# A change to a kernel

A Trainium2 kernel in raw Bass. Each change is traced through the code before it is run; then its result is given, and at the end why.

## The inputs

From the reference program:

~~~python
kernel_name = 'mk_xattn_ffn_d1_seqx_r8_c3c947'
~~~

The reference program's inputs, by name, type and shape:

~~~text
x: float32 [16, 128, 256]
ctx_2048: float32 [16, 128, 256]
L0_xattn_time_decay: float32 [256]
L0_xattn_time_first: float32 [256]
L0_ffn_W1: float32 [1024, 256]
L0_ffn_W2: float32 [256, 1024]
~~~

## The kernel

This version passes the check below.

~~~python
from contextlib import ExitStack
import concourse.bass as bass
from concourse import mybir
P = 128
EPS = 1e-5
Q_SCALE = 0.1
Q_MAX = 32767.0
Q_MIN = -32768.0
ALU = mybir.AluOpType
ACT = mybir.ActivationFunctionType
F32 = mybir.dt.float32
I16 = mybir.dt.int16
U16 = mybir.dt.uint16
I32 = mybir.dt.int32
F16 = mybir.dt.float16
BF16 = mybir.dt.bfloat16
Z_SCALE = 2048.0
A_SCALE = 16.0
AX_X = mybir.AxisListType.X
def build_wkv_ffn(nc, x, ctx_v, time_decay, time_first, w1, w2, out):
    NB, T, C = x.shape
    F = w1.shape[0]
    CH = C // P
    FT = F // P
    SIZES = (2, 4, 4, 4, 2)
    G = len(SIZES)
    STARTS = [sum(SIZES[:g]) for g in range(G)]
    GB = max(SIZES)
    GT = GB * T
    assert T == P and GT == 512 and CH == 2 and w2.shape == (C, F) and sum(SIZES) == NB
    A_BUF = 4
    Q_BUF = 3
    LAG = 3
    POOL_HIGH = (0, 1, 2, 3, 4, 5, 6, 7)
    ACT_QUANT = (0, 1, 2, 3, 4, 5, 6, 7)
    def batches(g):
        return slice(STARTS[g], STARTS[g] + SIZES[g])
    def pair(tile, g):
        return tile[:, 0:2 * SIZES[g] * T]
    def as_steps(view):
        return view.rearrange("p (a b t) -> p a b t", a=2, t=T)
    def done_by(owned, n):
        return sum(m % FT in owned for m in range(n + 1))
    with ExitStack() as ctx:
        def sb(name, shape, dt=F32):
            return ctx.enter_context(nc.sbuf_tensor(name, shape, dt))
        def psum(name, shape):
            return ctx.enter_context(nc.psum_tensor(name, shape, F32))
        def sem(name):
            return ctx.enter_context(nc.semaphore(name))
        ident = sb("ident", [P, P])
        xs = sb("xs", [P, NB, C])
        ev_nat = sb("ev_nat", [P, NB, C])
        e_nat = sb("e_nat", [P, NB, C])
        w1_nat = sb("w1_nat", [P, FT, C])
        w2_nat = sb("w2_nat", [P, CH, F])
        w1T = sb("w1T", [P, CH, F])
        w2T = sb("w2T", [P, FT, C])
        w1Tb = sb("w1Tb", [P, CH, F], BF16)
        w2Tb = sb("w2Tb", [P, FT, C], BF16)
        low_bits = sb("low_bits", [P, 2])
        ones = sb("ones", [P, P])
        n_inexact = sb("n_inexact", [P, 1])
        inexact = sb("inexact", [1, 1], I32)
        out_scale = sb("out_scale", [P, 1])
        par = sb("par", [P, 2, CH])
        par_t = sb("par_t", [P, 3, CH])
        decay = sb("decay", [P, CH])
        em = sb("em", [P, CH])
        eu = sb("eu", [P, CH])
        keep = sb("keep", [P, 2 * GT])
        decay_row = sb("decay_row", [P, CH, 2 * GT])
        minus_half = sb("minus_half", [P, GB])
        st1 = sb("st1", [P, NB, 6])
        mv1 = sb("mv1", [P, NB, 2])
        ve1 = sb("ve1", [P, NB])
        rstd1 = sb("rstd1", [P, NB])
        nmr1 = sb("nmr1", [P, NB])
        st2 = sb("st2", [P, NB, 6])
        mv2 = sb("mv2", [P, NB, 2])
        ve2 = sb("ve2", [P, NB])
        rstd2 = sb("rstd2", [P, NB])
        state = [sb(f"state{h}", [P, 2 * GT]) for h in range(CH)]
        ee = [sb(f"ee{h}", [P, 2 * GT]) for h in range(CH)]
        num = sb("num", [P, CH * GT])
        den = sb("den", [P, CH * GT])
        log_den = sb("log_den", [P, CH * GT])
        rden = sb("rden", [P, CH * GT])
        newton = sb("newton", [P, CH * GT])
        y_neg = sb("y_neg", [P, CH * GT])
        z = sb("z", [P, GB, C])
        zT = [sb(f"zT{p}", [P, CH * GT]) for p in range(2)]
        zT_hi = [sb(f"zT_hi{p}", [P, CH * GT], F16) for p in range(2)]
        zT_lo = [sb(f"zT_lo{p}", [P, CH * GT], F16) for p in range(2)]
        hq = sb("hq", [P, Q_BUF, GT], I16)
        act = sb("act", [P, A_BUF, GT])
        act_hi = sb("act_hi", [P, A_BUF, GT], F16)
        act_lo = sb("act_lo", [P, A_BUF, GT], F16)
        out_sb = sb("out_sb", [P, 2, GB, C])
        ps_wkv = psum("ps_wkv", [P, 2 * GT])
        ps_yz = psum("ps_yz", [P, 2 * GT])
        ps_h = psum("ps_h", [P, 2, GT])
        ps_o = psum("ps_o", [P, GB, C])
        x_in = [sem(f"x_in{g}") for g in range(G)]
        v_in = [sem(f"v_in{g}") for g in range(G)]
        par_in = sem("par_in")
        w1_in = sem("w1_in")
        w2_in = sem("w2_in")
        out_done = [sem(f"out_done{p}") for p in range(2)]
        consts_filled = sem("consts_filled")
        ident_ready = sem("ident_ready")
        par_steps = sem("par_steps")
        signs_ready = sem("signs_ready")
        coeffs_ready = sem("coeffs_ready")
        decay_ready = sem("decay_ready")
        stats1 = sem("stats1")
        aggr1 = sem("aggr1")
        var1_ready = sem("var1_ready")
        rstd1_ready = sem("rstd1_ready")
        nmr1_ready = sem("nmr1_ready")
        e_ready = sem("e_ready")
        ev_ready = sem("ev_ready")
        wkv_turned = sem("wkv_turned")
        scanned = sem("scanned")
        ee_ready = sem("ee_ready")
        numden_ready = sem("numden_ready")
        log_ready = sem("log_ready")
        rden_ready = sem("rden_ready")
        newton_ready = sem("newton_ready")
        y_ready = sem("y_ready")
        y_turned = sem("y_turned")
        x1_ready = sem("x1_ready")
        stats2 = sem("stats2")
        aggr2 = sem("aggr2")
        var2_ready = sem("var2_ready")
        rstd2_ready = sem("rstd2_ready")
        z_ready = sem("z_ready")
        z_turned = sem("z_turned")
        zT_ready = sem("zT_ready")
        w_turned = sem("w_turned")
        w_copied = sem("w_copied")
        w_rounded = sem("w_rounded")
        bits_ready = sem("bits_ready")
        bits_summed = sem("bits_summed")
        inexact_ready = sem("inexact_ready")
        zT_hi_ready = sem("zT_hi_ready")
        zT_lo_ready = sem("zT_lo_ready")
        hi_by_pool = sem("hi_by_pool")
        hi_by_dve = sem("hi_by_dve")
        act_lo_ready = sem("act_lo_ready")
        h_ready = sem("h_ready")
        hq_by_dve = sem("hq_by_dve")
        hq_by_act = sem("hq_by_act")
        act_ready = sem("act_ready")
        act_used = sem("act_used")
        sum_ready = sem("sum_ready")
        def wkv_banks(g, h):
            return ps_yz if (g, h) == (0, 1) else ps_wkv
        V, S, PL, PE = nc.vector, nc.scalar, nc.gpsimd, nc.tensor
        ps_free = [ps_h[:, 0, :], ps_h[:, 1, :],
                   ps_o[:, 0:2, :].rearrange("p b c -> p (b c)"), ps_o[:, 2:4, :].rearrange("p b c -> p (b c)")]
        def weight_step(n):
            if n < 4:
                h, q = n // 2, n % 2
                src = [w1_nat[:, 4 * q + i, h * P:(h + 1) * P] for i in range(4)]
                return src, w1T[:, h, 4 * q * P:(4 * q + 4) * P]
            m = n - 4
            src = [w2_nat[:, d, (2 * m + i) * P:(2 * m + i + 1) * P] for i in range(2) for d in range(CH)]
            return src, w2T[:, 2 * m:2 * m + 2, :].rearrange("p f c -> p (f c)")
        block = ctx.enter_context(nc.Block())
        @block.sync
        def _(sp):
            for g in range(G):
                b = batches(g)
                sp.dma_start(xs[:, b, :], x[b].rearrange("b t c -> t b c")).then_inc(x_in[g], 16)
                if g == 0:
                    sp.dma_start(par[:, 0, :], time_decay.rearrange("(h p) -> p h", p=P),
                                 allow_slow_non_contiguous=True).then_inc(par_in, 16)
                    sp.dma_start(par[:, 1, :], time_first.rearrange("(h p) -> p h", p=P),
                                 allow_slow_non_contiguous=True).then_inc(par_in, 16)
                sp.dma_start(ev_nat[:, b, :], ctx_v[b].rearrange("b t c -> t b c")).then_inc(v_in[g], 16)
                if g == 0:
                    sp.dma_start(w1_nat[:], w1.rearrange("(f p) c -> p f c", p=P)).then_inc(w1_in, 16)
                    sp.dma_start(w2_nat[:], w2.rearrange("(d p) f -> p d f", p=P)).then_inc(w2_in, 16)
            for g in range(G):
                sp.wait_ge(sum_ready, g + 1)
                sp.dma_start(out[batches(g)].rearrange("b t c -> t b c"),
                             out_sb[:, g % 2, 0:SIZES[g]]).then_inc(out_done[g % 2], 16)
            for p in range(2):
                sp.wait_ge(out_done[p], 16 * len(range(p, G, 2)))
        @block.gpsimd
        def _(pool):
            PL.memset(ident[:], 0.0).then_inc(consts_filled, 1)
            PL.memset(minus_half[:], -0.5).then_inc(consts_filled, 1)
            PL.memset(ones[:], 1.0).then_inc(consts_filled, 1)
            pool.wait_ge(consts_filled, 3)
            PL.affine_select(out=ident[:], in_=ident[:], compare_op=ALU.not_equal, fill=1.0, base=0,
                             pattern=[[-1, P]], channel_multiplier=1).then_inc(ident_ready, 1)
            def root1(g):
                pool.wait_ge(var1_ready, g + 1)
                PL.tensor_tensor(rstd1[:, batches(g)], ve1[:, batches(g)], minus_half[:, 0:SIZES[g]],
                                 ALU.pow).then_inc(rstd1_ready, 1)
            def times_v(g):
                b = batches(g)
                pool.wait_ge(e_ready, g + 1)
                pool.wait_ge(v_in[g], 16)
                PL.tensor_tensor(ev_nat[:, b, :], e_nat[:, b, :], ev_nat[:, b, :], ALU.mult).then_inc(ev_ready, 1)
            def root2(g):
                pool.wait_ge(var2_ready, g + 1)
                PL.tensor_tensor(rstd2[:, batches(g)], ve2[:, batches(g)], minus_half[:, 0:SIZES[g]],
                                 ALU.pow).then_inc(rstd2_ready, 1)
            def round_weights():
                pool.wait_ge(w_copied, 4)
                PL.tensor_scalar(w1Tb[:], w1T[:], 1.0, 1.0, ALU.mult, ALU.mult).then_inc(w_rounded, 1)
                pool.wait_ge(w_copied, 8)
                PL.tensor_scalar(w2Tb[:], w2T[:], 1.0, 1.0, ALU.mult, ALU.mult).then_inc(w_rounded, 1)
            def z_high(g):
                pool.wait_ge(zT_ready, g + 1)
                if g >= 2:
                    pool.wait_ge(h_ready, FT * (g - 1))
                PL.tensor_scalar(pair(zT_hi[g % 2], g), pair(zT[g % 2], g), 1.0, 1.0,
                                 ALU.mult, ALU.mult).then_inc(zT_hi_ready, 1)
            def high_part(g, f):
                n = FT * g + f
                pool.wait_ge(act_ready, n + 1)
                if n >= A_BUF:
                    pool.wait_ge(act_used, n - A_BUF + 1)
                t = slice(0, SIZES[g] * T)
                PL.tensor_scalar(act_hi[:, n % A_BUF, t], act[:, n % A_BUF, t], A_SCALE, 1.0,
                                 ALU.mult, ALU.mult).then_inc(hi_by_pool, 1)
            root1(0)
            times_v(0)
            root1(1)
            times_v(1)
            root1(2)
            round_weights()
            root2(0)
            z_high(0)
            times_v(2)
            for g in range(G):
                for f in range(FT):
                    if f in POOL_HIGH:
                        high_part(g, f)
                    if g + 1 < G:
                        if f == 0:
                            root2(g + 1)
                        if f == 4:
                            z_high(g + 1)
                    if g + 3 < G:
                        if f == 3:
                            root1(g + 3)
                        if f == 7:
                            times_v(g + 3)
        @block.scalar
        def _(a):
            def coefficients():
                a.wait_ge(signs_ready, 3)
                S.activation(par_t[:, 0, :], par_t[:, 0, :], ACT.Exp).then_inc(par_steps, 1)
                a.wait_ge(par_steps, 1)
                S.activation(decay[:], par_t[:, 0, :], ACT.Exp, scale=-1.0).then_inc(coeffs_ready, 1)
                S.activation(em[:], par_t[:, 1, :], ACT.Exp, scale=-1.0).then_inc(coeffs_ready, 1)
                S.activation(eu[:], par_t[:, 2, :], ACT.Exp).then_inc(coeffs_ready, 1)
            def exp_k(g):
                a.wait_ge(nmr1_ready, g + 1)
                for b in range(STARTS[g], STARTS[g] + SIZES[g]):
                    last = S.activation(e_nat[:, b, :], xs[:, b, :], ACT.Exp,
                                        scale=rstd1[:, b:b + 1], bias=nmr1[:, b:b + 1])
                last.then_inc(e_ready, 1)
            def scaled_copy(g, h):
                a.wait_ge(scanned, CH * g + h + 1)
                if g == 0 and h == 0:
                    a.wait_ge(coeffs_ready, 3)
                if g >= 1:
                    a.wait_ge(numden_ready, CH * (g - 1) + h + 1)
                S.activation(pair(ee[h], g), pair(wkv_banks(g, h), g), ACT.Copy,
                             scale=eu[:, h:h + 1]).then_inc(ee_ready, 1)
            def reciprocal_guess(g):
                a.wait_ge(numden_ready, CH * (g + 1))
                S.activation(pair(log_den, g), pair(den, g), ACT.Ln).then_inc(log_ready, 1)
                a.wait_ge(log_ready, g + 1)
                if g >= 1:
                    a.wait_ge(newton_ready, 2 * g)
                S.activation(pair(rden, g), pair(log_den, g), ACT.Exp, scale=-1.0).then_inc(rden_ready, 1)
            def weights(n):
                a.wait_ge(w_turned, n + 1)
                S.activation(weight_step(n)[1], ps_free[n % 4], ACT.Copy).then_inc(w_copied, 1)
            def copy_z(g):
                a.wait_ge(z_turned, g + 1)
                if g >= 2:
                    a.wait_ge(h_ready, FT * (g - 1))
                S.activation(pair(zT[g % 2], g), pair(ps_yz, g), ACT.Copy,
                             scale=Z_SCALE).then_inc(zT_ready, 1)
            def quantise(g, f):
                n = FT * g + f
                a.wait_ge(h_ready, n + 1)
                if n >= Q_BUF:
                    a.wait_ge(act_ready, n - Q_BUF + 1)
                t = slice(0, SIZES[g] * T)
                S.activation(hq[:, n % Q_BUF, t], ps_h[:, n % 2, t], ACT.Identity,
                             scale=1.0 / (Q_SCALE * Z_SCALE)).then_inc(hq_by_act, 1)
            def gelu(g, f):
                n = FT * g + f
                if f in ACT_QUANT:
                    a.wait_ge(hq_by_act, done_by(ACT_QUANT, n))
                else:
                    a.wait_ge(hq_by_dve, n + 1 - done_by(ACT_QUANT, n))
                if n >= A_BUF:
                    a.wait_ge(act_used, n - A_BUF + 1)
                t = slice(0, SIZES[g] * T)
                S.activation(act[:, n % A_BUF, t], hq[:, n % Q_BUF, t], ACT.Gelu_apprx_tanh,
                             scale=Q_SCALE).then_inc(act_ready, 1)
            S.preload_act_table_set("natural_log_exp_and_others")
            coefficients()
            exp_k(0)
            exp_k(1)
            scaled_copy(0, 0)
            scaled_copy(0, 1)
            for n in range(4):
                weights(n)
            reciprocal_guess(0)
            for n in range(4, 8):
                weights(n)
            scaled_copy(1, 0)
            exp_k(2)
            copy_z(0)
            scaled_copy(1, 1)
            reciprocal_guess(1)
            for g in range(G):
                for f in range(FT):
                    if f in ACT_QUANT:
                        quantise(g, f)
                    if f >= 1:
                        gelu(g, f - 1)
                    if g + 2 < G:
                        if f == 2:
                            scaled_copy(g + 2, 0)
                        if f == 4:
                            scaled_copy(g + 2, 1)
                        if f == 6:
                            S.preload_act_table_set("natural_log_exp_and_others")
                            reciprocal_guess(g + 2)
                            if g + 3 < G:
                                exp_k(g + 3)
                    if g + 1 < G and f == 4:
                        copy_z(g + 1)
                gelu(g, FT - 1)
        @block.vector
        def _(v):
            def statistics(g, source_ready, source_count, st, mv, ve, stats, aggr, var_ready):
                v.wait_ge(source_ready, source_count)
                for b in range(STARTS[g], STARTS[g] + SIZES[g]):
                    last = V.bn_stats(st[:, b, :], xs[:, b, :])
                last.then_inc(stats, 1)
                v.wait_ge(stats, g + 1)
                for b in range(STARTS[g], STARTS[g] + SIZES[g]):
                    last = V.bn_aggr(mv[:, b, :], st[:, b, :])
                last.then_inc(aggr, 1)
                v.wait_ge(aggr, g + 1)
                V.tensor_scalar(ve[:, batches(g)], mv[:, batches(g), 1], EPS, None,
                                ALU.add).then_inc(var_ready, 1)
            def statistics1(g):
                statistics(g, x_in[g], 16, st1, mv1, ve1, stats1, aggr1, var1_ready)
            def statistics2(g):
                statistics(g, x1_ready, g + 1, st2, mv2, ve2, stats2, aggr2, var2_ready)
            def shift1(g):
                b = batches(g)
                v.wait_ge(rstd1_ready, g + 1)
                V.scalar_tensor_tensor(out=nmr1[:, b], in0=mv1[:, b, 0], scalar=-1.0, in1=rstd1[:, b],
                                       op0=ALU.mult, op1=ALU.mult).then_inc(nmr1_ready, 1)
            def signs():
                v.wait_ge(par_in, 32)
                V.tensor_scalar(par_t[:, 0, :], par[:, 0, :], 30.0, None, ALU.min).then_inc(signs_ready, 1)
                V.tensor_scalar(par_t[:, 1, :], par[:, 1, :], 0.0, None, ALU.max).then_inc(signs_ready, 1)
                V.tensor_scalar(par_t[:, 2, :], par[:, 1, :], 0.0, None, ALU.min).then_inc(signs_ready, 1)
            def decay_rows():
                V.memset(keep[:], 1.0).then_inc(decay_ready, 1)
                v.wait_ge(decay_ready, 1)
                V.memset(keep[:].rearrange("p (n t) -> p n t", t=T)[:, :, 0:1], 0.0).then_inc(decay_ready, 1)
                v.wait_ge(decay_ready, 2)
                v.wait_ge(coeffs_ready, 3)
                for h in range(CH):
                    V.tensor_scalar(decay_row[:, h, :], keep[:], decay[:, h:h + 1], None,
                                    ALU.mult).then_inc(decay_ready, 1)
                v.wait_ge(decay_ready, 4)
            def look_at_weights():
                for k, (w, arrived) in enumerate(((w1_nat, w1_in), (w2_nat, w2_in))):
                    v.wait_ge(arrived, 16)
                    halves = w[:].rearrange("p a b -> p (a b)").bitcast(U16).rearrange("p (n e) -> p n e", e=2)
                    V.tensor_reduce(low_bits[:, k:k + 1], halves[:, :, 0], AX_X,
                                    ALU.max).then_inc(bits_ready, 1)
            def judge_weights():
                v.wait_ge(bits_summed, 1)
                V.tensor_reduce(n_inexact[:], ps_free[0][:, 0:2], AX_X, ALU.add).then_inc(inexact_ready, 1)
                v.wait_ge(inexact_ready, 1)
                V.tensor_copy(inexact[:], n_inexact[0:1, :]).then_inc(inexact_ready, 1)
                V.tensor_scalar(out_scale[:], n_inexact[:], 0.0, 1.0 - 1.0 / A_SCALE,
                                ALU.is_gt, ALU.mult).then_inc(inexact_ready, 1)
                v.wait_ge(inexact_ready, 3)
                V.tensor_scalar(out_scale[:], out_scale[:], 1.0 / A_SCALE, None,
                                ALU.add).then_inc(inexact_ready, 1)
                v.wait_ge(inexact_ready, 4)
            def scan(g, h):
                v.wait_ge(wkv_turned, CH * g + h + 1)
                V.tensor_tensor_scan(pair(state[h], g), pair(decay_row[:, h, :], g),
                                     pair(wkv_banks(g, h), g), 0.0,
                                     ALU.mult, ALU.add).then_inc(scanned, 1)
            def combine(g, h):
                v.wait_ge(scanned, CH * g + h + 1)
                v.wait_ge(ee_ready, CH * g + h + 1)
                past, own = as_steps(pair(state[h], g)), as_steps(pair(ee[h], g))
                for a, t in enumerate((num, den)):
                    to = as_steps(pair(t, g))[:, h]
                    V.scalar_tensor_tensor(out=to[:, :, 1:T], in0=past[:, a, :, 0:T - 1],
                                           scalar=em[:, h:h + 1], in1=own[:, a, :, 1:T],
                                           op0=ALU.mult, op1=ALU.add)
                    last = V.scalar_tensor_tensor(out=to[:, :, 0], in0=past[:, a, :, 0],
                                                  scalar=em[:, h:h + 1], in1=own[:, a, :, 0],
                                                  op0=ALU.mult, op1=ALU.add)
                last.then_inc(numden_ready, 1)
            def newton_step(g):
                v.wait_ge(rden_ready, g + 1)
                V.tensor_tensor(pair(newton, g), pair(den, g), pair(rden, g),
                                ALU.mult).then_inc(newton_ready, 1)
                v.wait_ge(newton_ready, 2 * g + 1)
                V.scalar_tensor_tensor(out=pair(newton, g), in0=pair(newton, g), scalar=2.0,
                                       in1=pair(rden, g), op0=ALU.subtract,
                                       op1=ALU.mult).then_inc(newton_ready, 1)
            def divide(g):
                v.wait_ge(newton_ready, 2 * g + 2)
                if g >= 1:
                    v.wait_ge(y_turned, g)
                V.tensor_tensor(pair(y_neg, g), pair(num, g), pair(newton, g),
                                ALU.mult).then_inc(y_ready, 1)
            def add_attention(g):
                own = xs[:, batches(g), :].rearrange("p b c -> p (b c)")
                v.wait_ge(y_turned, g + 1)
                V.tensor_tensor(own, own, pair(ps_yz, g), ALU.subtract).then_inc(x1_ready, 1)
            def normalise2(g):
                v.wait_ge(rstd2_ready, g + 1)
                if g >= 1:
                    v.wait_ge(z_turned, g)
                for i in range(SIZES[g]):
                    b = STARTS[g] + i
                    last = V.tensor_scalar(z[:, i, :], xs[:, b, :], mv2[:, b, 0:1], rstd2[:, b:b + 1],
                                           ALU.subtract, ALU.mult)
                last.then_inc(z_ready, 1)
            def z_low(g):
                v.wait_ge(zT_hi_ready, g + 1)
                if g >= 2:
                    v.wait_ge(h_ready, FT * (g - 1))
                V.tensor_tensor(pair(zT_lo[g % 2], g), pair(zT[g % 2], g), pair(zT_hi[g % 2], g),
                                ALU.subtract).then_inc(zT_lo_ready, 1)
            def quantise(g, f):
                n = FT * g + f
                v.wait_ge(h_ready, n + 1)
                if n >= Q_BUF:
                    v.wait_ge(act_ready, n - Q_BUF + 1)
                t = slice(0, SIZES[g] * T)
                V.tensor_scalar(hq[:, n % Q_BUF, t], ps_h[:, n % 2, t], 1.0 / (Q_SCALE * Z_SCALE), None,
                                ALU.mult).then_inc(hq_by_dve, 1)
            def high_part(g, f):
                n = FT * g + f
                v.wait_ge(act_ready, n + 1)
                if n >= A_BUF:
                    v.wait_ge(act_used, n - A_BUF + 1)
                t = slice(0, SIZES[g] * T)
                V.tensor_scalar(act_hi[:, n % A_BUF, t], act[:, n % A_BUF, t], A_SCALE, None,
                                ALU.mult).then_inc(hi_by_dve, 1)
            def low_part(g, f):
                n = FT * g + f
                if f in POOL_HIGH:
                    v.wait_ge(hi_by_pool, done_by(POOL_HIGH, n))
                else:
                    v.wait_ge(hi_by_dve, n + 1 - done_by(POOL_HIGH, n))
                t = slice(0, SIZES[g] * T)
                V.scalar_tensor_tensor(out=act_lo[:, n % A_BUF, t], in0=act[:, n % A_BUF, t],
                                       scalar=A_SCALE, in1=act_hi[:, n % A_BUF, t], op0=ALU.mult,
                                       op1=ALU.subtract).then_inc(act_lo_ready, 1)
            def add_ffn(g):
                v.wait_ge(act_used, FT * (g + 1))
                if g >= 2:
                    v.wait_ge(out_done[g % 2], 16 * (g // 2))
                V.scalar_tensor_tensor(out=out_sb[:, g % 2, 0:SIZES[g]].rearrange("p b c -> p (b c)"),
                                       in0=ps_o[:, 0:SIZES[g]].rearrange("p b c -> p (b c)"),
                                       scalar=out_scale[:],
                                       in1=xs[:, batches(g), :].rearrange("p b c -> p (b c)"),
                                       op0=ALU.mult, op1=ALU.add).then_inc(sum_ready, 1)
            signs()
            statistics1(0)
            shift1(0)
            statistics1(1)
            decay_rows()
            scan(0, 0)
            shift1(1)
            combine(0, 0)
            scan(0, 1)
            combine(0, 1)
            statistics1(2)
            shift1(2)
            newton_step(0)
            divide(0)
            look_at_weights()
            add_attention(0)
            statistics2(0)
            scan(1, 0)
            normalise2(0)
            combine(1, 0)
            z_low(0)
            judge_weights()
            scan(1, 1)
            combine(1, 1)
            newton_step(1)
            divide(1)
            for g in range(G):
                for f in range(FT):
                    if f not in ACT_QUANT:
                        quantise(g, f)
                    if f >= 2:
                        if f - 2 not in POOL_HIGH:
                            high_part(g, f - 2)
                        low_part(g, f - 2)
                    if g + 1 < G:
                        if f == 0:
                            add_attention(g + 1)
                            statistics2(g + 1)
                        if f == 2:
                            normalise2(g + 1)
                        if f == 5:
                            z_low(g + 1)
                    if g + 2 < G:
                        if f == 1:
                            scan(g + 2, 0)
                        if f == 3:
                            scan(g + 2, 1)
                            combine(g + 2, 0)
                        if f == 5:
                            combine(g + 2, 1)
                        if f == 7:
                            newton_step(g + 2)
                            divide(g + 2)
                    if g + 3 < G:
                        if f == 2:
                            statistics1(g + 3)
                        if f == 4:
                            shift1(g + 3)
                for f in (FT - 2, FT - 1):
                    if f not in POOL_HIGH:
                        high_part(g, f)
                    low_part(g, f)
                add_ffn(g)
        @block.tensor
        def _(pe):
            def turn_wkv(g, h):
                u = CH * g + h
                if u >= 2:
                    pe.wait_ge(scanned, u if u > 2 else 1)
                    pe.wait_ge(ee_ready, u if u > 2 else 1)
                pe.wait_ge(ev_ready, g + 1)
                to = as_steps(pair(wkv_banks(g, h), g))
                for a, src in enumerate((ev_nat, e_nat)):
                    for i in range(SIZES[g]):
                        last = PE.transpose(to[:, a, i, :], src[:, STARTS[g] + i, h * P:(h + 1) * P],
                                            ident[:])
                last.then_inc(wkv_turned, 1)
            def turn_weights(n):
                if n == 0:
                    pe.wait_ge(w1_in, 16)
                if n == 4:
                    pe.wait_ge(w2_in, 16)
                if n >= 4:
                    pe.wait_ge(w_copied, n - 3)
                for i, src in enumerate(weight_step(n)[0]):
                    last = PE.transpose(ps_free[n % 4][:, i * P:(i + 1) * P], src, ident[:])
                last.then_inc(w_turned, 1)
            def turn_y(g):
                pe.wait_ge(y_ready, g + 1)
                if g >= 1:
                    pe.wait_ge(zT_ready, g)
                y = as_steps(pair(y_neg, g))
                for i in range(SIZES[g]):
                    for h in range(CH):
                        to = i * C + h * P
                        last = PE.transpose(ps_yz[:, to:to + P], y[:, h, i, :], ident[:])
                last.then_inc(y_turned, 1)
            def turn_z(g):
                pe.wait_ge(x1_ready, g + 1)
                pe.wait_ge(z_ready, g + 1)
                to = as_steps(pair(ps_yz, g))
                for h in range(CH):
                    for i in range(SIZES[g]):
                        last = PE.transpose(to[:, h, i, :], z[:, i, h * P:(h + 1) * P], ident[:])
                last.then_inc(z_turned, 1)
            def ask_weights():
                pe.wait_ge(w_copied, 8)
                pe.wait_ge(bits_ready, 2)
                PE.matmul(ps_free[0][:, 0:2], ones[:], low_bits[:], start=True,
                          stop=True).then_inc(bits_summed, 1)
                pe.wait_ge(w_rounded, 2)
                pe.wait_ge(inexact_ready, 2)
                return pe.value_load(inexact[0:1, 0:1])
            def hidden(g, f, split):
                n = FT * g + f
                if f == 0:
                    pe.wait_ge(zT_lo_ready, g + 1)
                if n >= 2:
                    if (n - 2) % FT in ACT_QUANT:
                        pe.wait_ge(hq_by_act, done_by(ACT_QUANT, n - 2))
                    else:
                        pe.wait_ge(hq_by_dve, n - 1 - done_by(ACT_QUANT, n - 2))
                weights, parts = (w1Tb, (zT_hi, zT_lo)) if split else (w1T, (zT,))
                products = [(h, part) for h in range(CH) for part in parts]
                for k, (h, part) in enumerate(products):
                    gt = SIZES[g] * T
                    last = PE.matmul(ps_h[:, n % 2, 0:gt], weights[:, h, f * P:(f + 1) * P],
                                     part[g % 2][:, h * gt:(h + 1) * gt],
                                     start=(k == 0), stop=(k == len(products) - 1))
                last.then_inc(h_ready, 1)
            def project(g, f, split):
                n = FT * g + f
                if f == 0 and g >= 1:
                    pe.wait_ge(sum_ready, g)
                pe.wait_ge(act_lo_ready, n + 1)
                weights, parts = (w2Tb, (act_hi, act_lo)) if split else (w2T, (act,))
                for i in range(SIZES[g]):
                    for part in parts:
                        last = PE.matmul(ps_o[:, i, :], part[:, n % A_BUF, i * T:(i + 1) * T],
                                         weights[:, f, :],
                                         start=(f == 0 and i % 2 == 0 and part is parts[0]),
                                         stop=(f == FT - 1), skip_group_check=True)
                last.then_inc(act_used, 1)
            def feed_forward(split):
                for g in range(G):
                    for f in range(FT):
                        hidden(g, f, split)
                        if g + 2 < G:
                            if f == 0:
                                turn_wkv(g + 2, 0)
                            if f == 2:
                                turn_wkv(g + 2, 1)
                        if g + 1 < G and f == 3:
                            turn_z(g + 1)
                        if f >= LAG:
                            project(g, f - LAG, split)
                    for f in range(FT - LAG, FT):
                        project(g, f, split)
                    if g + 2 < G:
                        turn_y(g + 2)
            pe.wait_ge(ident_ready, 1)
            turn_wkv(0, 0)
            turn_wkv(0, 1)
            for n in range(4):
                turn_weights(n)
            turn_wkv(1, 0)
            for n in range(4, 8):
                turn_weights(n)
            turn_y(0)
            turn_z(0)
            turn_wkv(1, 1)
            changed = ask_weights()
            turn_y(1)
            with pe.If(changed):
                feed_forward(split=False)
            with pe.Else():
                feed_forward(split=True)
_INS = ["x", "ctx_2048", "L0_xattn_time_decay", "L0_xattn_time_first", "L0_ffn_W1", "L0_ffn_W2"]
def kernel(**inputs):
    import numpy as _np
    import concourse.bacc as _bacc
    from concourse import mybir as _mybir
    from concourse.bass_utils import run_bass_kernel_spmd as _run
    nc = _bacc.Bacc("TRN2", target_bir_lowering=False, num_devices=1)
    arrays, args = {}, []
    for name in _INS:
        a = _np.ascontiguousarray(inputs[name])
        arrays[f"in_{name}"] = a
        args.append(nc.dram_tensor(f"in_{name}", a.shape, _mybir.dt.from_np(a.dtype), kind="ExternalInput").ap())
    shape = arrays["in_x"].shape
    args.append(nc.dram_tensor("out_dram", shape, _mybir.dt.float32, kind="ExternalOutput").ap())
    build_wkv_ffn(nc, *args)
    r = _run(nc, [arrays], core_ids=[0])
    return r.results[0]["out_dram"]
~~~

## The check

Each version is built for the chip and then run in the instruction-level simulator with its race detector on. The run must end, and the outputs must be finite and agree with the reference within bounds. A version can fail by a data race, a semaphore race, a deadlock, NaN or inf, wrong values, a read of memory that it has not written, or a refusal by the build. The simulator fills memory that was never written with NaN and refuses most reads of bytes that still belong to an earlier tile.

## Change 1, to the kernel above

~~~diff
--- before.py
+++ after.py
@@ -39,6 +39,10 @@
         return tile[:, 0:2 * SIZES[g] * T]
     def as_steps(view):
         return view.rearrange("p (a b t) -> p a b t", a=2, t=T)
+    def n_of(g, f):
+        return FT * g + f
+    def before(g, f, k):
+        return (FT * g + f - k) // FT, (FT * g + f - k) % FT
     def done_by(owned, n):
         return sum(m % FT in owned for m in range(n + 1))
     with ExitStack() as ctx:
@@ -109,6 +113,7 @@
         out_done = [sem(f"out_done{p}") for p in range(2)]
         consts_filled = sem("consts_filled")
         ident_ready = sem("ident_ready")
+        keep_ready = sem("keep_ready")
         par_steps = sem("par_steps")
         signs_ready = sem("signs_ready")
         coeffs_ready = sem("coeffs_ready")
@@ -192,8 +197,10 @@
         def _(pool):
             PL.memset(ident[:], 0.0).then_inc(consts_filled, 1)
             PL.memset(minus_half[:], -0.5).then_inc(consts_filled, 1)
+            PL.memset(keep[:], 1.0).then_inc(consts_filled, 1)
             PL.memset(ones[:], 1.0).then_inc(consts_filled, 1)
-            pool.wait_ge(consts_filled, 3)
+            pool.wait_ge(consts_filled, 4)
+            PL.memset(keep[:].rearrange("p (n t) -> p n t", t=T)[:, :, 0:1], 0.0).then_inc(keep_ready, 1)
             PL.affine_select(out=ident[:], in_=ident[:], compare_op=ALU.not_equal, fill=1.0, base=0,
                              pattern=[[-1, P]], channel_multiplier=1).then_inc(ident_ready, 1)
             def root1(g):
@@ -233,24 +240,25 @@
             root1(1)
             times_v(1)
             root1(2)
+            root1(3)
+            times_v(2)
+            root2(0)
+            root1(4)
+            z_high(0)
             round_weights()
-            root2(0)
-            z_high(0)
-            times_v(2)
+            times_v(3)
             for g in range(G):
                 for f in range(FT):
-                    if f in POOL_HIGH:
-                        high_part(g, f)
-                    if g + 1 < G:
-                        if f == 0:
-                            root2(g + 1)
-                        if f == 4:
-                            z_high(g + 1)
-                    if g + 3 < G:
-                        if f == 3:
-                            root1(g + 3)
-                        if f == 7:
-                            times_v(g + 3)
+                    if f == 2 and g + 1 < G:
+                        root2(g + 1)
+                    if n_of(g, f) >= 1 and (f - 1) % FT in POOL_HIGH:
+                        high_part(*before(g, f, 1))
+                    if f == 6 and g + 1 < G:
+                        z_high(g + 1)
+                    if f == 6 and g == 0:
+                        times_v(4)
+            if FT - 1 in POOL_HIGH:
+                high_part(G - 1, FT - 1)
         @block.scalar
         def _(a):
             def coefficients():
@@ -315,35 +323,37 @@
             exp_k(1)
             scaled_copy(0, 0)
             scaled_copy(0, 1)
-            for n in range(4):
+            for n in range(2):
                 weights(n)
             reciprocal_guess(0)
-            for n in range(4, 8):
+            exp_k(2)
+            scaled_copy(1, 0)
+            for n in range(2, 5):
                 weights(n)
-            scaled_copy(1, 0)
-            exp_k(2)
+            exp_k(3)
+            for n in range(5, 8):
+                weights(n)
             copy_z(0)
             scaled_copy(1, 1)
             reciprocal_guess(1)
+            exp_k(4)
             for g in range(G):
                 for f in range(FT):
+                    if n_of(g, f) >= 1:
+                        gelu(*before(g, f, 1))
                     if f in ACT_QUANT:
                         quantise(g, f)
-                    if f >= 1:
-                        gelu(g, f - 1)
                     if g + 2 < G:
-                        if f == 2:
+                        if f == 0:
                             scaled_copy(g + 2, 0)
-                        if f == 4:
+                        if f == 3:
                             scaled_copy(g + 2, 1)
-                        if f == 6:
+                        if f == 5:
                             S.preload_act_table_set("natural_log_exp_and_others")
                             reciprocal_guess(g + 2)
-                            if g + 3 < G:
-                                exp_k(g + 3)
-                    if g + 1 < G and f == 4:
+                    if g + 1 < G and f == 5:
                         copy_z(g + 1)
-                gelu(g, FT - 1)
+            gelu(G - 1, FT - 1)
         @block.vector
         def _(v):
             def statistics(g, source_ready, source_count, st, mv, ve, stats, aggr, var_ready):
@@ -373,15 +383,12 @@
                 V.tensor_scalar(par_t[:, 1, :], par[:, 1, :], 0.0, None, ALU.max).then_inc(signs_ready, 1)
                 V.tensor_scalar(par_t[:, 2, :], par[:, 1, :], 0.0, None, ALU.min).then_inc(signs_ready, 1)
             def decay_rows():
-                V.memset(keep[:], 1.0).then_inc(decay_ready, 1)
-                v.wait_ge(decay_ready, 1)
-                V.memset(keep[:].rearrange("p (n t) -> p n t", t=T)[:, :, 0:1], 0.0).then_inc(decay_ready, 1)
-                v.wait_ge(decay_ready, 2)
+                v.wait_ge(keep_ready, 1)
                 v.wait_ge(coeffs_ready, 3)
                 for h in range(CH):
                     V.tensor_scalar(decay_row[:, h, :], keep[:], decay[:, h:h + 1], None,
                                     ALU.mult).then_inc(decay_ready, 1)
-                v.wait_ge(decay_ready, 4)
+                v.wait_ge(decay_ready, 2)
             def look_at_weights():
                 for k, (w, arrived) in enumerate(((w1_nat, w1_in), (w2_nat, w2_in))):
                     v.wait_ge(arrived, 16)
@@ -490,64 +497,68 @@
             shift1(0)
             statistics1(1)
             decay_rows()
+            shift1(1)
             scan(0, 0)
-            shift1(1)
+            scan(0, 1)
             combine(0, 0)
-            scan(0, 1)
             combine(0, 1)
             statistics1(2)
             shift1(2)
+            scan(1, 0)
             newton_step(0)
             divide(0)
-            look_at_weights()
+            statistics1(3)
+            shift1(3)
+            combine(1, 0)
             add_attention(0)
             statistics2(0)
-            scan(1, 0)
+            scan(1, 1)
+            statistics1(4)
+            shift1(4)
             normalise2(0)
-            combine(1, 0)
+            combine(1, 1)
+            look_at_weights()
             z_low(0)
             judge_weights()
-            scan(1, 1)
-            combine(1, 1)
             newton_step(1)
             divide(1)
+            scan(2, 0)
             for g in range(G):
                 for f in range(FT):
+                    if n_of(g, f) >= 2:
+                        gb, fb = before(g, f, 2)
+                        if fb not in POOL_HIGH:
+                            high_part(gb, fb)
+                        low_part(gb, fb)
                     if f not in ACT_QUANT:
                         quantise(g, f)
-                    if f >= 2:
-                        if f - 2 not in POOL_HIGH:
-                            high_part(g, f - 2)
-                        low_part(g, f - 2)
+                    if f == LAG and g >= 1:
+                        add_ffn(g - 1)
                     if g + 1 < G:
-                        if f == 0:
+                        if f == 1:
                             add_attention(g + 1)
                             statistics2(g + 1)
-                        if f == 2:
+                        if f == 3:
                             normalise2(g + 1)
-                        if f == 5:
+                        if f == 7:
                             z_low(g + 1)
                     if g + 2 < G:
-                        if f == 1:
-                            scan(g + 2, 0)
-                        if f == 3:
+                        if f == 2:
+                            combine(g + 2, 0)
                             scan(g + 2, 1)
-                            combine(g + 2, 0)
-                        if f == 5:
+                        if f == 4:
                             combine(g + 2, 1)
+                        if f == 6:
+                            newton_step(g + 2)
                         if f == 7:
-                            newton_step(g + 2)
                             divide(g + 2)
-                    if g + 3 < G:
-                        if f == 2:
-                            statistics1(g + 3)
-                        if f == 4:
-                            shift1(g + 3)
-                for f in (FT - 2, FT - 1):
-                    if f not in POOL_HIGH:
-                        high_part(g, f)
-                    low_part(g, f)
-                add_ffn(g)
+                    if g + 3 < G and f == 7:
+                        scan(g + 3, 0)
+            for f in (FT - 2, FT - 1):
+                if f not in POOL_HIGH:
+                    high_part(G - 1, f)
+                low_part(G - 1, f)
+            add_ffn(G - 1)
         @block.tensor
         def _(pe):
             def turn_wkv(g, h):
@@ -632,32 +643,34 @@
                 for g in range(G):
                     for f in range(FT):
                         hidden(g, f, split)
-                        if g + 2 < G:
+                        if g + 1 < G:
                             if f == 0:
-                                turn_wkv(g + 2, 0)
-                            if f == 2:
-                                turn_wkv(g + 2, 1)
-                        if g + 1 < G and f == 3:
-                            turn_z(g + 1)
-                        if f >= LAG:
-                            project(g, f - LAG, split)
-                    for f in range(FT - LAG, FT):
-                        project(g, f, split)
-                    if g + 2 < G:
-                        turn_y(g + 2)
+                                turn_y(g + 1)
+                            if f == 4:
+                                turn_z(g + 1)
+                        if g + 2 < G and f == 1:
+                            turn_wkv(g + 2, 1)
+                        if g + 3 < G and f == 6:
+                            turn_wkv(g + 3, 0)
+                        if n_of(g, f) >= LAG:
+                            project(*before(g, f, LAG), split)
+                for f in range(FT - LAG, FT):
+                    project(G - 1, f, split)
             pe.wait_ge(ident_ready, 1)
             turn_wkv(0, 0)
             turn_wkv(0, 1)
-            for n in range(4):
+            for n in range(2):
                 turn_weights(n)
             turn_wkv(1, 0)
+            for n in range(2, 4):
+                turn_weights(n)
+            turn_y(0)
+            turn_wkv(1, 1)
             for n in range(4, 8):
                 turn_weights(n)
-            turn_y(0)
             turn_z(0)
-            turn_wkv(1, 1)
+            turn_wkv(2, 0)
             changed = ask_weights()
-            turn_y(1)
             with pe.If(changed):
                 feed_forward(split=False)
             with pe.Else():
~~~

### Trace

1. The hunks, in order.
   - Helpers `n_of` and `before`: index arithmetic only.
   - New semaphore `keep_ready`.
   - Pool prologue: fills `keep`; the `consts_filled` threshold goes from 3 to 4.
   - Pool order: `root1(3)`, `root1(4)`, `times_v(2..4)`, `round_weights`, and `high_part` one step later.
   - ACT: `exp_k(2..4)` moved into the prologue; weights split 2/3/3; `gelu` before `quantise`; `scaled_copy` at f 0 and 3; `reciprocal_guess` and `copy_z` at 5.
   - DVE: `decay_rows` loses its two memsets and waits for 2. Scans, combines, statistics and `low_part` are reordered, and `add_ffn(g-1)` runs at f=3.
   - PE: `turn_y(g+1)` at f=0, `turn_wkv(g+2,1)` at 1, `turn_z` at 4, `turn_wkv(g+3,0)` at 6, `project` delayed by three across groups, prologue reordered.

2. Fill of `keep`. Pool issues four memsets, each +1 on `consts_filled`, then waits for 4, so the strided zero write follows the full write of ones. It alone raises `keep_ready`. DVE waits `keep_ready` 1 and `coeffs_ready` 3 before reading. `decay_ready` now gets only the two `tensor_scalar` increments, and the wait is 2. `ones` is covered because `ident_ready` is raised after the wait for 4. Pool writes SBUF only, which is legal. This closes.

3. Does the prologue deadlock? PE runs wkv(0,0), wkv(0,1), w0, w1, wkv(1,0), w2, w3, turn_y(0), wkv(1,1), w4..7, turn_z(0), wkv(2,0), ask.
   - DVE `scan(0,0)` and `scan(0,1)` need `wkv_turned` 1 and 2; the combines need `ee_ready` 1 and 2, which ACT gives before w0.
   - `shift1(2)` needs `root1(2)`, behind `times_v(1)`, which needs `exp_k(1)`; that needs `shift1(1)`, now before `scan(0,0)`.
   - `newton_step(0)` needs `reciprocal_guess(0)`, behind w0 and w1, which PE turns early.
   - `shift1(3)` needs `root1(3)`, directly after `root1(2)`.
   - `combine(1,0)` needs `ee_ready` 3, from `scaled_copy(1,0)` behind `exp_k(2)` with `nmr1_ready` 3.
   - `turn_y(0)` needs `y_ready` 1, raised before `combine(1,0)`.
   - `turn_wkv(1,1)` needs `scanned` and `ee_ready` 3, both issued.

4. The tightest wait there: `combine(1,1)` needs `ee_ready` 4, from `scaled_copy(1,1)`, queued behind w7 and `copy_z(0)`. `copy_z(0)` needs `turn_z(0)`, hence `z_ready` 1 from `normalise2(0)`, which DVE issues before `combine(1,1)`. `normalise2(0)` needs `root2(0)`, behind `times_v(2)`, which needs only `exp_k(2)`. `shift1(4)` needs `root1(4)`, behind `root2(0)`, whose `var2_ready` is raised by the earlier `statistics2(0)`. `exp_k(3)` between the weights needs `shift1(3)`, issued earlier. w7 needs `w_copied` 4, available after ACT's w3. No cycle.

5. Rest of the prologue. `z_low(0)` needs `z_high(0)`, ahead of `round_weights`. `turn_wkv(2,0)` needs `scanned` 4, `ee_ready` 4 and `ev_ready` 3. `ask_weights` needs `bits_ready` 2, given by `look_at_weights` before `judge_weights`, and `w_rounded` 2. `scan(2,0)` needs `wkv_turned` 5, before ask on PE. `times_v(3)` needs `exp_k(3)`, before w5. Closed.

6. Is a `ps_wkv` bank overwritten early? Turns come in order u = 0,1,2,3,4, then 5 (g=0,f=1), 6 (g=0,f=6), 7, 8, 9. Each u>2 waits `scanned` and `ee_ready` at u, so both readers of u−1 have finished; u=2 waits for unit 0 since unit 1 sits in `ps_yz`. `scan(0,1)` before `combine(0,0)` lets `scan(0,1)` read `ps_yz` while ACT reads `ps_wkv`: different banks, so the PSUM collision rule of the Trainium skill's PSUM page is not met.

7. `ps_yz`. `turn_y(0)` needs `y_ready` 1, hence both combines of group 0, hence unit 1 read by DVE and ACT. `turn_y(g+1)` waits `y_ready` g+2 and `zT_ready` g+1, so `copy_z(g)` is done. `turn_z(g+1)` waits `x1_ready` g+2, so `add_attention` has read. Only one engine uses it at a time.

8. Single SBUF buffers.
   - `state[0]`: `scan(1,0)` follows `combine(0,0)`, with DVE's waits on `stats` and `aggr` in `statistics1(2)` between them; `scan(g+3,0)` at f=7 follows `combine(g+2,0)` at f=2, with the wait on `rden_ready` in `newton_step(g+2)` between them.
   - `state[1]`: `scan(g+2,1)` at f=2 follows `combine(g+1,1)` at the previous f=4.
   - `ee[h]`: `numden_ready` 2(g−1)+h+1 matches the still ordered combine sequence.
   - `num`/`den`: `combine(1,0)` comes after `divide(0)`, and `newton_step(0)` waited `rden_ready` 1, so ACT's Ln read is over. `combine(g+2,0)` at f=2 follows `divide(g+1)`.
   - `y_neg`: `divide(2)` at g=0,f=7 waits `y_turned` 2, given by PE at f=0.
   - `rden`: `reciprocal_guess(2)` waits `newton_ready` 4, complete after `newton_step(1)`.

9. First trips, g=0. ACT f=0: quantise 0, `scaled_copy(2,0)` with `scanned` 5. PE f=1: `turn_wkv(2,1)` needs `ee_ready` 5, met. DVE f=1: `add_attention(1)` needs `y_turned` 2. Pool f=2: `root2(1)` needs `var2_ready` 2, from DVE f=1. DVE f=2: low 0 needs Pool's high 0 at f=1 and gelu 0 at ACT f=1; `scan(2,1)` has `wkv_turned` 6. DVE f=3: `normalise2(1)`. PE f=4: `turn_z(1)`. DVE f=4: `combine(2,1)` with `ee_ready` 6 from ACT f=3. ACT f=5: Ln with `numden_ready` 6, then `copy_z(1)`. DVE f=6: Newton. Pool f=6: `z_high(1)`, `times_v(4)`. PE f=6: `turn_wkv(3,0)`. DVE f=7: `z_low(1)`, `divide(2)`, `scan(3,0)`. Every dependency points backwards.

10. Rings at step n. `gelu(n-1)` waits `act_used` n−4, from `project(n-5)` at PE step n−2. `high_part(n-1)` on Pool waits the same count. `low_part(n-2)` on DVE follows `high_part(n-2)`. `project(n-3)` needs low n−3, from DVE step n−1. `hidden(n)` needs `hq_by_act` n−1, raised at ACT step n−2. `quantise(n)` needs `act_ready` n−2, and ACT has issued gelu n−1. Slots of `act` and `act_lo` are rewritten only after their project. Closed.

11. Group boundary. `add_ffn(0)` at DVE g=1,f=3 (n=11) waits `act_used` 8, from `project(0,7)` at PE n=10. That needs low 7, at DVE n=9. PE n=11 issues `project(1,0)` after `sum_ready` 1, so its writes cannot disturb `ps_o` during the read. PE n=10 waits on nothing later than DVE n=9. At the end: DVE lows 38 and 39 after the loop, Pool high 39, ACT gelu 39, PE projects 37..39, then `add_ffn(4)` at `act_used` 40. `before(4,3,3)` is (4,0). All 40 are covered once.

12. Parity buffers. `copy_z(2)` at g=1,f=5 waits `h_ready` 8; `z_high(2)` and `z_low(2)` do too. Group 0's hidden products end at 8, so `zT`, `zT_hi` and `zT_lo` are free. `z`: `normalise2(2)` waits `z_turned` 2. `out_sb` keeps its `out_done` waits.

13. Tables and the branch. `exp_k(2..4)` run before the first gelu, under the preloaded exp/ln set; later Ln/Exp pairs follow the repeated preload. `turn_y(1)` now sits in both branches through `feed_forward`, so neither path misses it. `ps_h[0]` is overwritten by `hidden(0,0)` only after `inexact_ready` 2, which follows the reduce that reads it.

14. Weighing. No fault was found. The riskiest new access is `project(1,0)` writing `ps_o` close to the delayed `add_ffn(0)`; it is closed by `pe.wait_ge(sum_ready, g)`. The riskiest wait is `combine(1,1)` behind `copy_z(0)`, closed by `normalise2(0)` standing before it. The forecast is that the version passes, with leftover risk in a missed cross-engine ordering.

Verdict before the run: it passes the check (chance of passing: 91 in 100).

### Result

The version passed the check.

## Why change 1 passed

A near version deadlocked:

~~~text
DeadlockException: Deadlock detected!
simulate(): machine quiescent with 18 timeline(s) still parked — deadlock:
  Core 0: DVE waits for PL, PL waits for ACT, ACT waits for PE, PE waits for DVE.
  The program has branches, so an instruction said to be still to come may never run.
  Core 0: DVE is stuck at I-719 (TensorScalarPtr, kernel.py:378): rstd1_ready (Sem125) is 4 and must be >= 5. PL I-118 (TensorTensor, kernel.py:208) wo
~~~

From that version to this one:

~~~diff
--- before.py
+++ after.py
@@ -242,10 +242,10 @@
             root1(2)
             root1(3)
+            times_v(2)
             root2(0)
+            root1(4)
             z_high(0)
-            times_v(2)
             round_weights()
             times_v(3)
-            root1(4)
             for g in range(G):
                 for f in range(FT):
~~~

The easiest place to break was the Pool prologue order, now that DVE runs `statistics1(4)` and `shift1(4)` before `normalise2(0)`. `shift1(4)` waits `rstd1_ready` 5, which `root1(4)` supplies. In this version `root1(4)` stands before `z_high(0)`, directly behind `root2(0)`. The earlier `statistics2(0)` feeds `root2(0)`, and `times_v(2)` ahead of it needs `exp_k(2)` and `v_in[2]`.

The near version placed `root1(4)` after `z_high(0)`. Its message reads `rstd1_ready` 4 where 5 is needed, and prints the ring DVE, PL, ACT, PE, DVE. In the code that ring is:
- DVE is in `shift1(4)`, waiting for `root1(4)`.
- Pool is held at `z_high(0)`, waiting for `zT_ready` 1 from ACT's `copy_z(0)`.
- `copy_z(0)` waits `z_turned` 1 from PE's `turn_z(0)`.
- `turn_z(0)` waits `z_ready` 1 from `normalise2(0)`, which DVE issues after `shift1(4)`.

The PL entry is cut off, so reading the named TensorTensor as the unissued `root1(4)` is likely rather than printed. The rule comes from the code: each queue runs in program order, so a producer must not sit behind an instruction that depends on its consumer. The moves of `times_v(2)`, and of `root1(4)` past `times_v(3)`, do not form this ring by themselves (traced, not run).

On a chip. No chip run of this version is shown, and a pass in the simulator leaves that open.

The trace in hindsight. The forecast was right. Step 4 decided it: it traced `shift1(4)` to "`root1(4)`, behind `root2(0)`", and `root2(0)` back to `statistics2(0)`. It did not say that `z_high(0)` must stay behind `root1(4)`, and step 14 named `combine(1,1)` as the riskiest wait instead.

Step 4 is false in "which needs only `exp_k(2)`": `times_v(2)` waits `e_ready` 3 and also `v_in[2]` 16. That DMA depends on no compute, so the conclusion stands. Step 1 is false for one item of "`exp_k(2..4)` moved into the prologue": `exp_k(2)` already stood in the prologue and only moved earlier there, ahead of `scaled_copy(1, 0)`; only `exp_k(3)` and `exp_k(4)` left the loop. Nothing later rests on that.

The pass settles the missed cross-engine ordering left open in step 14, as far as the checker's run reached it. The run takes one side of `pe.If(changed)`, and which side is not printed.

To carry over. When later-group work is hoisted into a prologue of in-order queues, follow each hoisted wait to its producer, and check that nothing ahead of that producer on its own queue depends on work the waiting engine issues after the wait.
